# A change to a kernel

A Trainium2 kernel in raw Bass. Each change is traced through the code before it is run; then its result is given, and at the end why.

## The inputs

From the reference program:

~~~python
kernel_name = 'mk_flamingo_gated_d1_seqx_r8_4a3878'
~~~

The reference program's inputs, by name, type and shape:

~~~text
x: float32 [16, 128, 128]
ctx_1024: float32 [16, 128, 128]
g_xattn: float32 [1]
g_ffn: float32 [1]
L0_xattn_Wq: float32 [128, 128]
L0_xattn_bq: float32 [128]
L0_xattn_Wk: float32 [128, 128]
L0_xattn_bk: float32 [128]
L0_xattn_Wv: float32 [128, 128]
L0_xattn_bv: float32 [128]
L0_xattn_Wo: float32 [128, 128]
L0_xattn_bo: float32 [128]
L0_ffn_gate_w: float32 [128, 8]
L0_ffn_gate_b: float32 [8]
L0_ffn_w1: float32 [8, 128, 512]
L0_ffn_b1: float32 [8, 512]
L0_ffn_w2: float32 [8, 512, 128]
L0_ffn_b2: float32 [8, 128]
~~~

## The kernel

This version passes the check below. Parts that the changes do not touch are left out, as marked.

~~~python
import numpy as np
import concourse.bass as bass
from concourse import mybir
from contextlib import ExitStack
SEQS, QLEN, D = 16, 128, 128
HEADS, HD = 16, 8
EXPERTS, HID = 8, 512
TOKENS = SEQS * QLEN
P = 128
CHUNK = 4
CT = CHUNK * QLEN
CHUNKS = SEQS // CHUNK
HALF = SEQS // 2
PAIRS = HEADS // 2
TERMS = 6
SLOTS = 8
HALVES = 2
ROWS = 64
MAX_SLOT, MAX_STEP = 6, 32
NPART = 3
VW = HD + 1
VZ = 2 * VW
HC = HID // P
CAP = TOKENS + P
TILES = TOKENS // P + EXPERTS - 1
RW = 2 * D + 1
WROW = HID + HC * D + HC
WARM = 10
EPS = 1e-5
FIRST_PACK = (("wk", D), ("bk", 1), ("wq", D), ("bq", 1), ("ident", P), ("bv", 1))
LATE_PACK = (("wv", D), ("wo", D), ("gate_w", EXPERTS), ("eights", EXPERTS), ("region", EXPERTS), ("upto", EXPERTS * EXPERTS),
             ("tiles_no", TILES), ("token_no", SEQS), ("b2f", D), ("my_expert", 1), ("spare", RW))
HALF_PACK = (("identb", P), ("before", P))
ROW_PACK = (("bo", D), ("gate_b", EXPERTS), ("gates", 2))
TERM_PARTS = {"q": (0, 1, 2, 0, 1, 0), "k": (0, 0, 0, 1, 1, 2)}
def build(nc, io):
    fp32, bf16 = mybir.dt.float32, mybir.dt.bfloat16
    i32, u32 = mybir.dt.int32, mybir.dt.uint32
    ALU, ACT, AX = mybir.AluOpType, mybir.ActivationFunctionType, mybir.AxisListType
    ds = bass.ds
    rows_dram = nc.dram_tensor("rows_dram", [EXPERTS * CAP + P, RW], fp32, kind="Internal").ap()
    with ExitStack() as ctx:
        def sb(name, shape, dt=fp32):
            return ctx.enter_context(nc.sbuf_tensor(name, shape, dt))
        def sem(name):
            return ctx.enter_context(nc.semaphore(name))
# ... lines 47 to 49 left out
        def field(pack, fields, name):
            at = 0
            for n, w in fields:
                if n == name:
                    return packs[pack][:, at:at + w]
                at += w
        wk, bk, wq, bq, ident, bv = (field("first", FIRST_PACK, n) for n, _ in FIRST_PACK)
        (wv, wo, gate_w, eights, region, upto, tiles_no, token_no, b2f, my_expert, spare) = (
            field("late", LATE_PACK, n) for n, _ in LATE_PACK)
        upto = upto.rearrange("p (e f) -> p e f", e=EXPERTS)
        token_no = token_no.bitcast(i32)
        identb, before = (field("half", HALF_PACK, n) for n, _ in HALF_PACK)
# ... lines 62 to 65 left out
        routed = sb("routed", [P, SEQS, RW])
# ... lines 67 to 95 left out
        count = sb("count", [P, EXPERTS])
        rowpos = sb("rowpos", [P, SEQS], u32)
        ntiles_i = sb("ntiles_i", [P, EXPERTS], i32)
        ntiles, ends, adjust = (sb(n, [P, EXPERTS]) for n in ("ntiles", "ends", "adjust"))
        tab8 = sb("tab8", [P, EXPERTS, EXPERTS])
        past = sb("past", [P, TILES, EXPERTS])
        past2 = sb("past2", [P, TILES, EXPERTS])
        tile_e, tile_r = sb("tile_e", [P, TILES]), sb("tile_r", [P, TILES])
        tab = sb("tab", [1, 2 * TILES], i32)
        pad_rows = sb("pad_rows", [1, EXPERTS], i32)
        R = 6
        spaces = {"qst": qst[:, :, :, :].rearrange("p c g t -> p (c g t)").bitcast(fp32), "ctxT": ctxT[:, :]}
        used = {"qst": 0, "ctxT": 0}
        def take(n, place="qst"):
            used[place] += n
            assert used[place] <= spaces[place].shape[-1]
            return spaces[place][:, used[place] - n:used[place]]
        wexp = sb("wexp", [P, EXPERTS, WROW])
        w1cur = [take(HID + HC) for u in range(R)]
        rows = [take(RW) for u in range(R)]
        rowsT = [take(P, "ctxT") for u in range(R)]
        hidT = [take(HC * P).rearrange("p (c t) -> p c t", c=HC) for u in range(R)]
        result = [take(D, "ctxT") for u in range(R)]
        tokens = [sb(f"tokens{u}", [P, 1], i32) for u in range(R)]
        b2r = sb("b2r", [P, D])
        b2p = sb("b2p", [P, D], bf16)
        b2m = sb("b2m", [P, D], bf16)
        pick = sb("pick", [P, TILES], bf16)
        first_pair, second_pair, shifted_pair = (ctx.enter_context(nc.psum_tensor(f"pair{i}", [P, 2 * CT], fp32))
                                                 for i in range(3))
        act_bank, dve_bank = (ctx.enter_context(nc.psum_tensor(f"bank{i}", [P, CT], fp32)) for i in (6, 7))
# ... lines 127 to 138 left out
        s_clear = {n: sem(f"{n}_stack_cleared") for n in "kq"}
        s_ones = sem("ones_ready")
        s_kones = sem("k_ones_loaded")
        s_spare = sem("spare_stored")
        s_rstd = sem("rstd_ready")
        s_shift1 = sem("row_shift_ready")
        s_veps = sem("variance_plus_eps_ready")
# ... lines 146 to 186 left out
        s_rank = sem("ranks_ready")
        s_routed = sem("routed_rows_ready")
        s_scat = sem("routed_rows_scattered")
        s_tab = sem("tile_table_ready")
        s_padrow = sem("pad_rows_ready")
        s_pad = sem("pads_stored")
        s_tile = [sem(f"tile_loaded_{u}") for u in range(R)]
        s_wexp = sem("expert_weights_loaded")
        s_w1 = sem("w1_in_place")
# ... lines 196 to 200 left out
        s_rv = sem("relu_by_dve")
        s_down = sem("expert_out_ready")
# ... lines 203 to 205 left out
            def __init__(self, eng, s):
                self.eng, self.sem, self.n, self.base = eng, s, 0, 0
            def after(self, ins):
                self.n += 1
                ins.then_inc(self.sem, 1)
                self.eng.wait_ge(self.sem, self.base + self.n)
            def loop(self, i, length, since):
                self.base, self.n = since + i * length, 0
        def wait(eng, s, value):
            if not (isinstance(value, int) and value <= 0):
                eng.wait_ge(s, value)
# ... lines 217 to 224 left out
        def pipeline(eng, items, first, ring, one_step, more=None):
            def straight(n):
                one_step(lambda lag: Item(n, lag, ring) if 0 <= n - lag < items else None)
            for n in range(first):
                straight(n)
            with eng.Fori(0, (items - first) // ring) as i:
                for k in range(ring):
                    one_step(lambda lag: Item(first + k, lag, ring, i))
            for n in range(items, items + first):
                straight(n)
                if more:
                    more(n - items)
        LAG_MT, LAG_S2, LAG_PV, LAG_HT, LAG_OUT = 1, 3, 4, 5, 6
        LAG_UP, LAG_DOWN = 1, 2
        ROUTE_BANKS = (4, 7)
        EXPERTS_FIRST = 11
        assert (TILES - EXPERTS_FIRST) % R == 0 and EXPERTS_FIRST >= LAG_DOWN + R - 1
        def attention(one_step, more):
            for n in range(SEQS + LAG_OUT):
                one_step(lambda lag: n - lag if 0 <= n - lag < SEQS else None)
                if n >= SEQS:
                    more(n - SEQS)
        TURNS, SECOND_STATS, SECOND_ROWS = {2: 0, 3: 1, 5: 2}, {0: 0, 1: 1, 3: 2}, {1: 0, 2: 1, 4: 2}
        def chunk(c):
            return slice(c * CHUNK, (c + 1) * CHUNK)
        def experts(eng, one_step):
            pipeline(eng, TILES, EXPERTS_FIRST, R, one_step)
        def experts_straight(one_step):
            for n in range(TILES + LAG_DOWN):
                one_step(lambda lag: Item(n, lag, R) if 0 <= n - lag < TILES else None)
        def tok(u):
            return slice(u * QLEN, (u + 1) * QLEN)
        ALL_STACK = 16 * TERMS
        ALL_W = 16 * 2
        def seq_of(n):
            return n // CHUNK, tok(n % CHUNK)
        def pads(eng, parity):
            for e in range(parity, EXPERTS, 2):
                first = eng.value_load(pad_rows[0:1, e:e + 1], min_val=0, max_val=EXPERTS * CAP)
                eng.dma_start(rows_dram[ds(first, P), :], spare).then_inc(s_pad, 16)
        block = ctx.enter_context(nc.Block())
        @block.sync
        def _(sp):
            for c in range(CHUNKS):
                sp.dma_start(x[:, chunk(c), :], io["x"][:, chunk(c), :]).then_inc(s_xin[c], 16)
            def fill(n, c, k):
                for s in range(TERMS):
                    if TERM_PARTS[n][s] == k:
                        sp.dma_start(stack[n][s:P:SLOTS, c], part[n][c % 2][:, k, :]).then_inc(s_stack[n][c], 16)
            for c in range(CHUNKS):
                for n in "kq":
                    sp.wait_ge(s_clear[n], c + 1)
                    sp.wait_ge(s_high[n], c + 1)
                    fill(n, c, 0)
                    sp.wait_ge(s_mid[n], c + 1)
                    fill(n, c, 1)
                    sp.wait_ge(s_low[n], c + 1)
                    fill(n, c, 2)
                sp.dma_start(kst[MAX_SLOT:P:MAX_STEP, c].rearrange("r g t -> r (g t)"), io["ones"]).then_inc(s_kones, 16)
            for m in range(SEQS):
                c, t = seq_of(m)
                sp.wait_ge(s_mtc, m + 1)
                sp.dma_start(qst[MAX_SLOT:P:MAX_STEP, c, :, t], nmaxT[m % 2][:, :]).then_inc(s_mrow[m % 2], 16)
                if m % 2:
                    e = m // 2
                    sp.dma_start(wexp[:, e, :], io["wexp"][e * P:(e + 1) * P, :]).then_inc(s_wexp, 16)
            sp.wait_ge(s_padrow, 1)
            pads(sp, 0)
            sp.wait_ge(s_pad, 16 * EXPERTS)
            sp.wait_ge(s_spare, 16)
            sp.wait_ge(s_scat, 16 * SEQS)
            sp.wait_ge(s_tab, 1)
            def load_tile(item):
                if t := item(0):
                    first = sp.value_load(tab[0:1, ds(t.no + TILES, 1)], min_val=0, max_val=EXPERTS * CAP)
                    wait(sp, s_res, t.no - R + 1)
                    sp.dma_start(rows[t.u], rows_dram[ds(first, P), :]).then_inc(s_tile[t.u], 16)
            experts(sp, load_tile)
        @block.gpsimd
        def _(pool):
            order = Order(pool, s_pool)
            G = nc.gpsimd
            order.after(G.memset(power[:, :], -0.5))
            for c in range(CHUNKS):
                for n in "kq":
                    G.memset(stack[n][:, c].rearrange("r g t -> r (g t)").bitcast(u32), 0).then_inc(s_clear[n], 1)
                pool.wait_ge(s_veps, c + 1)
                order.after(G.tensor_tensor(rstd[:, chunk(c)], veps[:, chunk(c)], power[:, chunk(c)], ALU.pow))
                G.tensor_tensor(shift[:, chunk(c)], nmean[:, chunk(c)], rstd[:, chunk(c)], ALU.mult).then_inc(s_shift1, 1)
            pool.wait_ge(s_gates, 1)
            pool.wait_ge(s_xn, CHUNKS)
            order.after(G.tensor_tensor(bo, bo, gates[:, 0:1].to_broadcast([P, D]), ALU.mult))
            for c in range(CHUNKS):
                G.tensor_tensor(x[:, chunk(c), :], x[:, chunk(c), :], bo.unsqueeze(1).to_broadcast([P, CHUNK, D]), ALU.add)\
                 .then_inc(s_xb, 1)
            pool.wait_ge(s_w, ALL_W)
            pool.dma_start(rows_dram[EXPERTS * CAP:EXPERTS * CAP + P, :], spare).then_inc(s_spare, 16)
            for c in range(CHUNKS):
                pool.wait_ge(s_veps, CHUNKS + c + 1)
                G.tensor_tensor(rstd[:, chunk(c)], veps[:, chunk(c)], power[:, chunk(c)], ALU.pow).then_inc(s_rstd, 1)
            for c in range(CHUNKS):
                pool.wait_ge(s_routed, c + 1)
                for t in range(c * CHUNK, (c + 1) * CHUNK):
                    pool.indirect_dma_start(rows_dram, bass.IndirectOffsetOnAxis(ap=rowpos[:, t:t + 1], axis=0),
                                            routed[:, t, :], None).then_inc(s_scat, 16)
            for t in range(TILES):
                pool.wait_ge(s_res, t + 1)
                pool.indirect_dma_start(io["out"], bass.IndirectOffsetOnAxis(
                    ap=tokens[t % R][:, :].bitcast(u32), axis=0), result[t % R], None,
                    bounds_check=TOKENS - 1, oob_is_err=False).then_inc(s_out[t % R], 16)
            for u in range(R):
                pool.wait_ge(s_out[u], 16 * len(range(u, TILES, R)))
        @block.scalar
        def _(act):
# ... lines 339 to 352 left out
            def middle(n, c):
                act.wait_ge(s_rest[n], c + 1)
                nc.scalar.activation(part[n][c % 2][:, 1, :], rest[n][:, :], ACT.Copy).then_inc(s_mid[n], 1)
# ... lines 356 to 387 left out
            def one_step(item):
                m, s, v, h = item(LAG_MT), item(LAG_S2), item(LAG_PV), item(LAG_HT)
                for t in range(HALVES):
                    if s is not None:
                        if t == 0:
                            wait(act, s_pv, s - 1)
                        act.wait_ge(s_s2, HALVES * s + t + 1)
                        nc.scalar.activation(probs[s % 2][:, t].rearrange("p h g q -> p (h g q)"), shifted_pair[:, :], ACT.Exp,
                                             scale=HD ** -0.5).then_inc(s_exp, 1)
                    if t == 0:
                        if v is not None:
                            act.wait_ge(s_pv, v + 1)
                        if m is not None:
                            act.wait_ge(s_mt, m + 1)
                        if v is not None:
                            nc.scalar.activation(oT[v % 2][:, :, :], pv_out, ACT.Copy).then_inc(s_ot, 1)
                        if m is not None:
                            wait(act, s_mrow[m % 2], 16 * (m // 2))
                            nc.scalar.activation(nmaxT[m % 2][:, :], max_turned, ACT.Copy).then_inc(s_mtc, 1)
                if h is not None:
                    act.wait_ge(s_ht, h + 1)
                    wait(act, s_wo, h)
                    nc.scalar.activation(headsT[:, :], heads_turned, ACT.Identity, bias=bv).then_inc(s_htc, 1)
            def turned(c):
                act.wait_ge(s_rxt, c + 1)
                nc.scalar.activation(ctxT[:, c * CT:(c + 1) * CT], bank[c][:, :], ACT.Copy).then_inc(s_rxtc, 1)
            def more(n):
                if n in TURNS:
                    turned(TURNS[n])
            attention(one_step, more)
            def gate_exp(h):
                half = slice(h * HALF, (h + 1) * HALF)
                act.wait_ge(s_shift, h + 1)
                nc.scalar.activation(escore[:, half, :], logit[:, half, :], ACT.Exp).then_inc(s_gexp, 1)
            turned(CHUNKS - 1)
            gate_exp(0)
            gate_exp(1)
            act.wait_ge(s_padrow, 1)
            pads(act, 1)
            def expert_step(item):
                if t := item(0):
                    act.wait_ge(s_tt, t.no + 1)
                    wait(act, s_up, t.no - R + 1)
                    nc.scalar.activation(rowsT[t.u], bank[0][:, 0:P], ACT.Copy).then_inc(s_ttc, 1)
                if k := item(LAG_UP):
                    act.wait_ge(s_up, k.no + 1)
                    wait(act, s_down, k.no - R + 1)
                    for c in range(2):
                        ins = nc.scalar.activation(hidT[k.u][:, c, :], bank[1 + k.no2][:, c * P:(c + 1) * P], ACT.Relu,
                                                   bias=w1cur[k.u][:, HID + c:HID + c + 1])
                    ins.then_inc(s_ra, 1)
            experts(act, expert_step)
        @block.vector
        def _(dve):
            order = Order(dve, s_chain)
            V = nc.vector
# ... lines 444 to 494 left out
            def one_step(item):
                q, v, o = item(0), item(LAG_PV), item(LAG_OUT)
                if q is not None:
                    for t in range(HALVES):
                        dve.wait_ge(s_s1, HALVES * q + t + 1)
                        V.reduce_max(smax[q % 2][:, :, CHUNK * t:CHUNK * (t + 1)],
                                     score_pair[t][:, :].rearrange("p (h g k) -> p h g k", h=2, g=CHUNK), axis=AX.X)\
                         .then_inc(s_mx, 1)
                    wait(dve, s_mt, q - 1)
                    dve.wait_ge(s_mx, HALVES * (q + 1))
                    V.tensor_scalar(nmax[q % 2][:, :, 0, :], smax[q % 2][:, :, :], -1.0, None, ALU.mult).then_inc(s_nh, 1)
                    dve.wait_ge(s_nh, q + 1)
                    V.scalar_tensor_tensor(out=nmax[q % 2][:, :, 1, :], in0=smax[q % 2][:, :, :], scalar=-1.0,
                                           in1=nmax[q % 2][:, :, 0, :], op0=ALU.mult, op1=ALU.subtract).then_inc(s_nm, 1)
                if o is not None:
                    dve.wait_ge(s_wo, o + 1)
                if v is not None:
                    dve.wait_ge(s_ott, v + 1)
                    V.reciprocal(rsum[:, :, :], turned[:, :, :, HD]).then_inc(s_rs, 1)
                    dve.wait_ge(s_rs, v + 1)
                    wait(dve, s_ht, v)
                    V.tensor_tensor(heads_out[:, :, :, :], turned[:, :, :, 0:HD],
                                    rsum[:, :, :].unsqueeze(3).to_broadcast([P, PAIRS, 2, HD]), ALU.mult).then_inc(s_norm, 1)
                if o is not None:
                    if o % CHUNK == 0:
                        dve.wait_ge(s_xb, o // CHUNK + 1)
                    V.scalar_tensor_tensor(out=x1[:, o, :], in0=projected, scalar=gates[:, 0:1], in1=x[:, o, :],
                                           op0=ALU.mult, op1=ALU.add).then_inc(s_x1, 1)
            def more(n):
                if n in SECOND_STATS:
                    second_stats(SECOND_STATS[n])
                if n in SECOND_ROWS:
                    second_rows(SECOND_ROWS[n])
# ... lines 528 to 531 left out
            def wide(a):
                return a.unsqueeze(2).to_broadcast(E8)
            def all_rows(a):
                return a.unsqueeze(1).to_broadcast(E8)
# ... lines 536 to 542 left out
            def best(h):
                (_, escore_, score_, _, hit_, _), (r1_, r2_, _, _) = halves(h)
                dve.wait_ge(s_gexp, h + 1)
                order.after(V.reduce_sum(r1_, escore_, axis=AX.X))
                order.after(V.reciprocal(r2_, r1_))
                order.after(V.tensor_tensor(score_, escore_, wide(r2_), ALU.mult))
                order.after(V.reduce_max(r1_, score_, axis=AX.X))
                order.after(V.tensor_tensor(hit_, score_, wide(r1_), ALU.is_equal))
                order.after(V.tensor_tensor(hit_, hit_, all_rows(eights), ALU.mult))
                order.after(V.reduce_max(r2_, hit_, axis=AX.X))
                order.after(V.tensor_tensor(hit_, all_rows(eights), wide(r2_), ALU.is_equal))
            def choose(h):
                (_, _, score_, score2_, hit_, chosen_), (r1_, r2_, r3_, r4_) = halves(h)
                half = slice(h * HALF, (h + 1) * HALF)
                order.after(V.scalar_tensor_tensor(out=score2_, in0=hit_, scalar=-2.0, in1=score_, op0=ALU.mult, op1=ALU.add))
                order.after(V.reduce_max(r3_, score2_, axis=AX.X))
                order.after(V.tensor_tensor(hit_, score2_, wide(r3_), ALU.is_equal))
                order.after(V.tensor_tensor(hit_, hit_, all_rows(eights), ALU.mult))
                order.after(V.reduce_max(r4_, hit_, axis=AX.X))
                order.after(V.tensor_tensor(r4_, r4_, r2_, ALU.subtract))
                order.after(V.tensor_scalar(r4_, r4_, 0.0, None, ALU.min))
                order.after(V.scalar_tensor_tensor(out=r4_, in0=r3_, scalar=0.0, in1=r4_, op0=ALU.is_gt, op1=ALU.mult))
                order.after(V.tensor_tensor(r2_, r2_, r4_, ALU.add))
                order.after(V.tensor_tensor(chosen_, all_rows(eights), wide(r2_), ALU.is_equal))
                V.tensor_copy(chosenb[:, half, :], chosen_).then_inc(s_oh, 1)
                order.after(V.tensor_tensor(hit_, chosen_, score_, ALU.mult))
                order.after(V.reduce_sum(weight[:, half], hit_, axis=AX.X))
                weigh(2 * h)
                dve.wait_ge(s_rank, h + 1)
                ranks = bank[ROUTE_BANKS[h]][:, 256:256 + (HALF + 1) * EXPERTS].rearrange("p (t e) -> p t e", e=EXPERTS)
                order.after(V.tensor_tensor(hit_, ranks[:, 0:HALF, :], all_rows(region), ALU.add))
                if h == 1:
                    V.tensor_tensor(pad_rows[:, :], region[0:1, :], ranks[0:1, HALF, :], ALU.add).then_inc(s_padrow, 1)
                    V.tensor_copy(count[:, :], ranks[:, HALF, :])
                order.after(V.tensor_tensor(hit_, hit_, chosen_, ALU.mult))
                order.after(V.reduce_sum(r1_, hit_, axis=AX.X))
                V.tensor_copy(rowpos[:, half], r1_).then_inc(s_routed, 1)
                weigh(2 * h + 1).then_inc(s_routed, 1)
# ... lines 581 to 594 left out
            V.tensor_copy(b2p[parts3[1], :], b2m[parts3[1], :])
            V.tensor_tensor(b2p[parts3[2], :], b2r[parts3[2], :], b2m[parts3[2], :], ALU.subtract).then_inc(s_b2, 1)
            shift_logits(1)
            best(1)
            choose(1)
            dve.wait_ge(s_routed, CHUNKS)
            order.after(V.tensor_scalar(ntiles_i[:, :], count[:, :], float(P - 1), None, ALU.add))
            order.after(V.tensor_scalar(ntiles_i[:, :], ntiles_i[:, :], 7, None, ALU.arith_shift_right))
            order.after(V.tensor_copy(ntiles[:, :], ntiles_i[:, :]))
            E88 = [P, EXPERTS, EXPERTS]
            order.after(V.tensor_tensor(tab8[:, :, :], upto, ntiles[:, :].unsqueeze(1).to_broadcast(E88), ALU.mult))
            order.after(V.reduce_sum(ends[:, :], tab8[:, :, :], axis=AX.X))
            ET = [P, TILES, EXPERTS]
            order.after(V.tensor_scalar(adjust[:, :], ntiles[:, :], -float(P), float(CAP), ALU.mult, ALU.add))
            order.after(V.tensor_tensor(past[:, :, :], ends[:, :].unsqueeze(1).to_broadcast(ET),
                                        tiles_no.unsqueeze(2).to_broadcast(ET), ALU.is_le))
            order.after(V.reduce_sum(tile_e[:, :], past[:, :, :], axis=AX.X))
            order.after(V.tensor_tensor(past2[:, :, :], past[:, :, :], adjust[:, :].unsqueeze(1).to_broadcast(ET), ALU.mult))
            order.after(V.reduce_sum(tile_r[:, :], past2[:, :, :], axis=AX.X))
            order.after(V.scalar_tensor_tensor(out=tile_r[:, :], in0=tiles_no[:, :], scalar=float(P), in1=tile_r[:, :],
                                               op0=ALU.mult, op1=ALU.add))
            order.after(V.tensor_scalar(tile_e[:, :], tile_e[:, :], float(EXPERTS - 1), None, ALU.min))
            V.tensor_scalar(pick[:, :], tile_e[:, :], my_expert, None, ALU.is_equal)
            V.tensor_scalar(tab[:, 0:TILES], tile_e[0:1, :], float(EXPERTS - 1), None, ALU.min)
            V.tensor_scalar(tab[:, TILES:2 * TILES], tile_r[0:1, :], float(EXPERTS * CAP), None, ALU.min).then_inc(s_tab, 1)
            dve.wait_ge(s_wexp, 16 * EXPERTS)
            dve.wait_ge(s_tab, 1)
            def expert_step(item):
                if t := item(0):
                    e = dve.value_load(tab[0:1, ds(t.no, 1)], min_val=0, max_val=EXPERTS - 1)
                    wait(dve, s_down, t.no - R + 1)
                    wait(dve, s_rv, t.no - R + 1)
                    V.tensor_copy(w1cur[t.u], wexp[:, ds(e, 1), HC * D:WROW].rearrange("p a w -> p (a w)")).then_inc(s_w1, 1)
                if k := item(LAG_UP):
                    dve.wait_ge(s_up, k.no + 1)
                    dve.wait_ge(s_w1, k.no + 1)
                    for c in range(2, HC):
                        ins = V.tensor_scalar(hidT[k.u][:, c, :], bank[3 + k.no2][:, (c - 2) * P:(c - 1) * P],
                                              w1cur[k.u][:, HID + c:HID + c + 1], 0.0, ALU.add, ALU.max)
                    ins.then_inc(s_rv, 1)
                if d := item(LAG_DOWN):
                    dve.wait_ge(s_down, d.no + 1)
                    wait(dve, s_out[d.u], 16 * d.lap)
                    V.tensor_copy(tokens[d.u][:, :], rows[d.u][:, 2 * D:RW].bitcast(i32))
                    V.scalar_tensor_tensor(out=result[d.u], in0=bank[5 + d.no2][:, 0:D], scalar=gates[:, 1:2],
                                           in1=rows[d.u][:, 0:D], op0=ALU.mult, op1=ALU.add).then_inc(s_res, 1)
            experts(dve, expert_step)
        @block.tensor
        def _(pe):
            M = nc.tensor.matmul
            def at(view):
                return view.rearrange("r c t -> r (c t)")
# ... lines 647 to 671 left out
            def rows64(hp):
                return slice(ROWS * hp, ROWS * (hp + 1))
# ... lines 674 to 743 left out
            def gate(h):
                pe.wait_ge(s_exp, HALVES * SEQS)
                pe.wait_ge(s_x1, SEQS)
                for b in range(h * HALF, (h + 1) * HALF):
                    if b % CHUNK == 0:
                        pe.wait_ge(s_rxtc, b // CHUNK + 1)
                    k = b - h * HALF
                    ins = M(bank[ROUTE_BANKS[h]][:, k * EXPERTS:(k + 1) * EXPERTS], ctxT[:, b * P:(b + 1) * P], gate_w,
                            start=True, stop=True)
                ins.then_inc(s_gate, 1)
            def rank(h):
                pe.wait_ge(s_oh, h + 1)
                width = HALF + h
                ranks = bank[ROUTE_BANKS[h]][:, 256:256 + width * EXPERTS].rearrange("p (t e) -> p t e", e=EXPERTS)
                earlier = SEQS if h else HALF - 1
                M(ranks, before, chosenb[:, h * HALF:h * HALF + width, :], start=True, stop=False)
                for b in range(earlier):
                    k = max(b + 1 - h * HALF, 0)
                    ins = M(ranks[:, k:, :], onesb[:, :], chosenb[:, b:b + 1, :].to_broadcast([P, width - k, EXPERTS]),
                            start=False, stop=b == earlier - 1)
                ins.then_inc(s_rank, 1)
            def more(n):
                if n in TURNS:
                    turn(TURNS[n])
# ... lines 768 to 770 left out
            rank(0)
            gate(1)
            rank(1)
            pe.wait_ge(s_tab, 1)
            pe.wait_ge(s_wexp, 16 * EXPERTS)
            pe.wait_ge(s_b2, 1)
            def expert_step(item):
                if t := item(0):
                    pe.wait_ge(s_tile[t.u], 16 * (t.lap + 1))
                    wait(pe, s_ttc, t.no)
                    nc.tensor.transpose(bank[0][:, 0:P], rows[t.u][:, D:2 * D], ident).then_inc(s_tt, 1)
                if k := item(LAG_UP):
                    pe.wait_ge(s_ttc, k.no + 1)
                    pe.wait_ge(s_w1, k.no + 1)
                    wait(pe, s_ra, k.no - 1)
                    wait(pe, s_rv, k.no - 1)
                    for c in range(HC):
                        out = bank[(1 if c < 2 else 3) + k.no2][:, c % 2 * P:(c % 2 + 1) * P]
                        ins = M(out, w1cur[k.u][:, c * P:(c + 1) * P], rowsT[k.u], start=True, stop=True)
                    ins.then_inc(s_up, 1)
                if d := item(LAG_DOWN):
                    e = pe.value_load(tab[0:1, ds(d.no, 1)], min_val=0, max_val=EXPERTS - 1)
                    wait(pe, s_res, d.no - 1)
                    out = bank[5 + d.no2][:, 0:D]
                    M(out, pick[:, ds(d.no, 1)].to_broadcast([P, P]), b2p[:, :], start=True, stop=False)
                    pe.wait_ge(s_ra, d.no + 1)
                    pe.wait_ge(s_rv, d.no + 1)
                    for c in range(HC):
                        ins = M(out, hidT[d.u][:, c, :], wexp[:, ds(e, 1), c * D:(c + 1) * D].rearrange("p a d -> p (a d)"),
                                start=False, stop=c == HC - 1)
                    ins.then_inc(s_down, 1)
            experts_straight(expert_step)
def kernel(x, ctx_1024, g_xattn, g_ffn, L0_xattn_Wq, L0_xattn_bq, L0_xattn_Wk, L0_xattn_bk, L0_xattn_Wv, L0_xattn_bv,
           L0_xattn_Wo, L0_xattn_bo, L0_ffn_gate_w, L0_ffn_gate_b, L0_ffn_w1, L0_ffn_b1, L0_ffn_w2, L0_ffn_b2):
    import concourse.bacc as bacc
    from concourse.bass_utils import run_bass_kernel_spmd
    import ml_dtypes
    a = {k: np.asarray(v) for k, v in dict(
        x=x, ctx=ctx_1024, wq=L0_xattn_Wq, bq=L0_xattn_bq, wk=L0_xattn_Wk, bk=L0_xattn_bk, wv=L0_xattn_Wv,
        bv=L0_xattn_bv, wo=L0_xattn_Wo, bo=L0_xattn_bo, gw=L0_ffn_gate_w, gb=L0_ffn_gate_b, w1=L0_ffn_w1,
        b1=L0_ffn_b1, w2=L0_ffn_w2, b2=L0_ffn_b2, gx=g_xattn, gf=g_ffn).items()}
    def by_parity(w):
        return w.reshape(PAIRS, 2, HD, -1).transpose(1, 2, 0, 3).reshape(D, -1)
    f, e = np.float32, np.arange(EXPERTS)
    spare = np.zeros((P, RW), f)
    spare[:, 2 * D] = np.full(P, TOKENS, np.int32).view(f)
    b2f, mine = np.zeros((P, D), f), np.full((P, 1), -1, f)
    for k in range(NPART):
        b2f[32 * k:32 * k + EXPERTS], mine[32 * k:32 * k + EXPERTS, 0] = a["b2"], e
    values = {
        "wq": by_parity(a["wq"]).T, "wk": by_parity(a["wk"]).T, "wv": a["wv"].T, "wo": a["wo"].T,
        "bq": by_parity(a["bq"]), "bk": by_parity(a["bk"]), "bv": a["bv"][:, None], "bo": a["bo"][None],
        "gates": np.concatenate([a["gx"], a["gf"]])[None], "gate_w": a["gw"], "gate_b": a["gb"][None],
        "b2f": b2f, "my_expert": mine, "ident": np.eye(P, dtype=f), "identb": np.eye(P, dtype=ml_dtypes.bfloat16),
        "before": np.triu(np.ones((P, P)), 1).astype(ml_dtypes.bfloat16),
        "eights": np.tile((EXPERTS - e).astype(f), (P, 1)), "region": np.tile((e * CAP).astype(f), (P, 1)),
        "upto": np.tile((e[None, :] <= e[:, None]).astype(f).reshape(1, -1), (P, 1)),
        "tiles_no": np.tile(np.arange(TILES, dtype=f), (P, 1)),
        "token_no": (np.arange(SEQS)[None, :] * P + np.arange(P)[:, None]).astype(np.int32).view(f),
        "spare": spare,
    }
    arrays = {
        **{n: np.concatenate([values[k] for k, _ in fields], axis=1)
           for n, fields in (("first", FIRST_PACK), ("late", LATE_PACK), ("half", HALF_PACK), ("row", ROW_PACK))},
        "ones": np.ones((4, PAIRS * CT), ml_dtypes.bfloat16),
        "x": a["x"].transpose(1, 0, 2), "ctxT": a["ctx"].transpose(2, 0, 1).reshape(D, TOKENS),
        "wexp": np.concatenate([a["w2"].reshape(EXPERTS, HC, P, D).transpose(0, 2, 1, 3).reshape(EXPERTS, P, HC * D), a["w1"],
                                a["b1"].reshape(EXPERTS, HC, P).transpose(0, 2, 1)], axis=2).reshape(EXPERTS * P, WROW),
    }
    nc = bacc.Bacc("TRN2", target_bir_lowering=False, num_devices=1)
    io, feed = {}, {}
    for name, v in arrays.items():
        v = np.ascontiguousarray(v)
        feed[f"in_{name}"] = v
        io[name] = nc.dram_tensor(f"in_{name}", v.shape, mybir.dt.from_np(v.dtype), kind="ExternalInput").ap()
    io["out"] = nc.dram_tensor("out", [TOKENS, D], mybir.dt.float32, kind="ExternalOutput").ap()
    build(nc, io)
    r = run_bass_kernel_spmd(nc, [feed], core_ids=[0])
    return r.results[0]["out"].reshape(SEQS, QLEN, D)
~~~

## The check

Each version is built for the chip and then run in the instruction-level simulator with its race detector on. The run must end, and the outputs must be finite and agree with the reference within bounds. A version can fail by a data race, a semaphore race, a deadlock, NaN or inf, wrong values, a read of memory that it has not written, or a refusal by the build. The simulator fills memory that was never written with NaN and refuses most reads of bytes that still belong to an earlier tile. The race detector takes semaphore waits and drains, with what follows from them, as order. Queue order serves between TensorE's matmuls and transposes, except in the row-tile case below; on another engine it does not order a compute instruction's write after an earlier compute instruction's read, whatever the distance. It also counts as data races, when nothing orders them, two engines on one PSUM bank and 32-partition quadrant, reads included; two matmuls from different row tiles of one tiling mode into one bank and quadrant; and two Pool instructions in which different Q7 cores both read or both write the same 16 partitions, the cores being counted from each operand's start partition. A wait on an engine's compute instruction covers its earlier compute instructions. Most reads of SBUF or PSUM bytes last written under another tensor's name are refused, padding included.

## Change 1, to the kernel above

~~~diff
--- before.py
+++ after.py
@@ -23,13 +23,14 @@
 HC = HID // P
 CAP = TOKENS + P
 TILES = TOKENS // P + EXPERTS - 1
+MORE = TILES - EXPERTS
 RW = 2 * D + 1
 WROW = HID + HC * D + HC
 WARM = 10
 EPS = 1e-5
 FIRST_PACK = (("wk", D), ("bk", 1), ("wq", D), ("bq", 1), ("ident", P), ("bv", 1))
 LATE_PACK = (("wv", D), ("wo", D), ("gate_w", EXPERTS), ("eights", EXPERTS), ("region", EXPERTS), ("upto", EXPERTS * EXPERTS),
-             ("tiles_no", TILES), ("token_no", SEQS), ("b2f", D), ("my_expert", 1), ("spare", RW))
+             ("slots_no", MORE), ("experts_no", EXPERTS), ("token_no", SEQS), ("b2f", D), ("my_expert", 1), ("spare", RW))
 HALF_PACK = (("identb", P), ("before", P))
 ROW_PACK = (("bo", D), ("gate_b", EXPERTS), ("gates", 2))
 TERM_PARTS = {"q": (0, 1, 2, 0, 1, 0), "k": (0, 0, 0, 1, 1, 2)}
@@ -54,7 +55,7 @@
                     return packs[pack][:, at:at + w]
                 at += w
         wk, bk, wq, bq, ident, bv = (field("first", FIRST_PACK, n) for n, _ in FIRST_PACK)
-        (wv, wo, gate_w, eights, region, upto, tiles_no, token_no, b2f, my_expert, spare) = (
+        (wv, wo, gate_w, eights, region, upto, slots_no, experts_no, token_no, b2f, my_expert, spare) = (
             field("late", LATE_PACK, n) for n, _ in LATE_PACK)
         upto = upto.rearrange("p (e f) -> p e f", e=EXPERTS)
         token_no = token_no.bitcast(i32)
@@ -98,10 +99,10 @@
         ntiles_i = sb("ntiles_i", [P, EXPERTS], i32)
         ntiles, ends, adjust = (sb(n, [P, EXPERTS]) for n in ("ntiles", "ends", "adjust"))
         tab8 = sb("tab8", [P, EXPERTS, EXPERTS])
-        past = sb("past", [P, TILES, EXPERTS])
-        past2 = sb("past2", [P, TILES, EXPERTS])
-        tile_e, tile_r = sb("tile_e", [P, TILES]), sb("tile_r", [P, TILES])
-        tab = sb("tab", [1, 2 * TILES], i32)
+        past = sb("past", [P, MORE, EXPERTS])
+        past2 = sb("past2", [P, MORE, EXPERTS])
+        tile_e, tile_r = (sb(n, [P, MORE]) for n in ("tile_e", "tile_r"))
+        tab = sb("tab", [1, 2 * MORE], i32)
         pad_rows = sb("pad_rows", [1, EXPERTS], i32)
         R = 6
         spaces = {"qst": qst[:, :, :, :].rearrange("p c g t -> p (c g t)").bitcast(fp32), "ctxT": ctxT[:, :]}
@@ -120,7 +121,8 @@
         b2r = sb("b2r", [P, D])
         b2p = sb("b2p", [P, D], bf16)
         b2m = sb("b2m", [P, D], bf16)
-        pick = sb("pick", [P, TILES], bf16)
+        pick = sb("pick", [P, MORE], bf16)
+        first_pick = sb("first_pick", [P, EXPERTS], bf16)
         first_pair, second_pair, shifted_pair = (ctx.enter_context(nc.psum_tensor(f"pair{i}", [P, 2 * CT], fp32))
                                                  for i in range(3))
         act_bank, dve_bank = (ctx.enter_context(nc.psum_tensor(f"bank{i}", [P, CT], fp32)) for i in (6, 7))
@@ -187,6 +189,7 @@
         s_rank = sem("ranks_ready")
         s_routed = sem("routed_rows_ready")
         s_scat = sem("routed_rows_scattered")
+        s_pick = sem("first_slots_bias_chosen")
         s_tab = sem("tile_table_ready")
         s_padrow = sem("pad_rows_ready")
         s_pad = sem("pads_stored")
@@ -237,8 +240,6 @@
         LAG_MT, LAG_S2, LAG_PV, LAG_HT, LAG_OUT = 1, 3, 4, 5, 6
         LAG_UP, LAG_DOWN = 1, 2
         ROUTE_BANKS = (4, 7)
-        EXPERTS_FIRST = 11
-        assert (TILES - EXPERTS_FIRST) % R == 0 and EXPERTS_FIRST >= LAG_DOWN + R - 1
         def attention(one_step, more):
             for n in range(SEQS + LAG_OUT):
                 one_step(lambda lag: n - lag if 0 <= n - lag < SEQS else None)
@@ -247,21 +248,19 @@
         TURNS, SECOND_STATS, SECOND_ROWS = {2: 0, 3: 1, 5: 2}, {0: 0, 1: 1, 3: 2}, {1: 0, 2: 1, 4: 2}
         def chunk(c):
             return slice(c * CHUNK, (c + 1) * CHUNK)
-        def experts(eng, one_step):
-            pipeline(eng, TILES, EXPERTS_FIRST, R, one_step)
-        def experts_straight(one_step):
+        def experts(one_step, more=None):
             for n in range(TILES + LAG_DOWN):
                 one_step(lambda lag: Item(n, lag, R) if 0 <= n - lag < TILES else None)
+                if more:
+                    more(n)
+        def first_weights(k):
+            return wexp[:, k.no, HC * D:WROW] if k.no < EXPERTS else w1cur[k.u]
         def tok(u):
             return slice(u * QLEN, (u + 1) * QLEN)
         ALL_STACK = 16 * TERMS
         ALL_W = 16 * 2
         def seq_of(n):
             return n // CHUNK, tok(n % CHUNK)
-        def pads(eng, parity):
-            for e in range(parity, EXPERTS, 2):
-                first = eng.value_load(pad_rows[0:1, e:e + 1], min_val=0, max_val=EXPERTS * CAP)
-                eng.dma_start(rows_dram[ds(first, P), :], spare).then_inc(s_pad, 16)
         block = ctx.enter_context(nc.Block())
         @block.sync
         def _(sp):
@@ -288,18 +287,26 @@
                 if m % 2:
                     e = m // 2
                     sp.dma_start(wexp[:, e, :], io["wexp"][e * P:(e + 1) * P, :]).then_inc(s_wexp, 16)
-            sp.wait_ge(s_padrow, 1)
-            pads(sp, 0)
-            sp.wait_ge(s_pad, 16 * EXPERTS)
-            sp.wait_ge(s_spare, 16)
             sp.wait_ge(s_scat, 16 * SEQS)
-            sp.wait_ge(s_tab, 1)
+            def pads():
+                sp.wait_ge(s_padrow, 1)
+                for e in range(EXPERTS):
+                    first = sp.value_load(pad_rows[0:1, e:e + 1], min_val=0, max_val=EXPERTS * CAP)
+                    sp.dma_start(rows_dram[ds(first, P), :], spare).then_inc(s_pad, 16)
             def load_tile(item):
                 if t := item(0):
-                    first = sp.value_load(tab[0:1, ds(t.no + TILES, 1)], min_val=0, max_val=EXPERTS * CAP)
+                    first = t.no * CAP
+                    if t.no == R:
+                        pads()
+                    if t.no >= EXPERTS:
+                        if t.no == EXPERTS:
+                            sp.wait_ge(s_pad, 16 * EXPERTS)
+                            sp.wait_ge(s_tab, 1)
+                        first = sp.value_load(tab[0:1, MORE + t.no - EXPERTS:MORE + t.no - EXPERTS + 1], min_val=0,
+                                              max_val=EXPERTS * CAP)
                     wait(sp, s_res, t.no - R + 1)
                     sp.dma_start(rows[t.u], rows_dram[ds(first, P), :]).then_inc(s_tile[t.u], 16)
-            experts(sp, load_tile)
+            experts(load_tile)
         @block.gpsimd
         def _(pool):
             order = Order(pool, s_pool)
@@ -318,7 +325,9 @@
                 G.tensor_tensor(x[:, chunk(c), :], x[:, chunk(c), :], bo.unsqueeze(1).to_broadcast([P, CHUNK, D]), ALU.add)\
                  .then_inc(s_xb, 1)
             pool.wait_ge(s_w, ALL_W)
-            pool.dma_start(rows_dram[EXPERTS * CAP:EXPERTS * CAP + P, :], spare).then_inc(s_spare, 16)
+            for e in range(EXPERTS + 1):
+                pool.dma_start(rows_dram[e * CAP:e * CAP + P, :], spare).then_inc(s_spare, 16)
+            pool.wait_ge(s_spare, 16 * (EXPERTS + 1))
             for c in range(CHUNKS):
                 pool.wait_ge(s_veps, CHUNKS + c + 1)
                 G.tensor_tensor(rstd[:, chunk(c)], veps[:, chunk(c)], power[:, chunk(c)], ALU.pow).then_inc(s_rstd, 1)
@@ -422,8 +431,6 @@
             turned(CHUNKS - 1)
             gate_exp(0)
             gate_exp(1)
-            act.wait_ge(s_padrow, 1)
-            pads(act, 1)
             def expert_step(item):
                 if t := item(0):
                     act.wait_ge(s_tt, t.no + 1)
@@ -434,9 +441,9 @@
                     wait(act, s_down, k.no - R + 1)
                     for c in range(2):
                         ins = nc.scalar.activation(hidT[k.u][:, c, :], bank[1 + k.no2][:, c * P:(c + 1) * P], ACT.Relu,
-                                                   bias=w1cur[k.u][:, HID + c:HID + c + 1])
+                                                   bias=first_weights(k)[:, HID + c:HID + c + 1])
                     ins.then_inc(s_ra, 1)
-            experts(act, expert_step)
+            experts(expert_step)
         @block.vector
         def _(dve):
             order = Order(dve, s_chain)
@@ -572,8 +579,9 @@
                 ranks = bank[ROUTE_BANKS[h]][:, 256:256 + (HALF + 1) * EXPERTS].rearrange("p (t e) -> p t e", e=EXPERTS)
                 order.after(V.tensor_tensor(hit_, ranks[:, 0:HALF, :], all_rows(region), ALU.add))
                 if h == 1:
-                    V.tensor_tensor(pad_rows[:, :], region[0:1, :], ranks[0:1, HALF, :], ALU.add).then_inc(s_padrow, 1)
-                    V.tensor_copy(count[:, :], ranks[:, HALF, :])
+                    order.after(V.tensor_copy(count[:, :], ranks[:, HALF, :]))
+                    V.scalar_tensor_tensor(out=pad_rows[:, :], in0=count[0:1, :], scalar=float(P), in1=region[0:1, :], op0=ALU.max,
+                                           op1=ALU.add).then_inc(s_padrow, 1)
                 order.after(V.tensor_tensor(hit_, hit_, chosen_, ALU.mult))
                 order.after(V.reduce_sum(r1_, hit_, axis=AX.X))
                 V.tensor_copy(rowpos[:, half], r1_).then_inc(s_routed, 1)
@@ -598,39 +606,48 @@
             best(1)
             choose(1)
             dve.wait_ge(s_routed, CHUNKS)
-            order.after(V.tensor_scalar(ntiles_i[:, :], count[:, :], float(P - 1), None, ALU.add))
-            order.after(V.tensor_scalar(ntiles_i[:, :], ntiles_i[:, :], 7, None, ALU.arith_shift_right))
-            order.after(V.tensor_copy(ntiles[:, :], ntiles_i[:, :]))
             E88 = [P, EXPERTS, EXPERTS]
-            order.after(V.tensor_tensor(tab8[:, :, :], upto, ntiles[:, :].unsqueeze(1).to_broadcast(E88), ALU.mult))
-            order.after(V.reduce_sum(ends[:, :], tab8[:, :, :], axis=AX.X))
-            ET = [P, TILES, EXPERTS]
-            order.after(V.tensor_scalar(adjust[:, :], ntiles[:, :], -float(P), float(CAP), ALU.mult, ALU.add))
-            order.after(V.tensor_tensor(past[:, :, :], ends[:, :].unsqueeze(1).to_broadcast(ET),
-                                        tiles_no.unsqueeze(2).to_broadcast(ET), ALU.is_le))
-            order.after(V.reduce_sum(tile_e[:, :], past[:, :, :], axis=AX.X))
-            order.after(V.tensor_tensor(past2[:, :, :], past[:, :, :], adjust[:, :].unsqueeze(1).to_broadcast(ET), ALU.mult))
-            order.after(V.reduce_sum(tile_r[:, :], past2[:, :, :], axis=AX.X))
-            order.after(V.scalar_tensor_tensor(out=tile_r[:, :], in0=tiles_no[:, :], scalar=float(P), in1=tile_r[:, :],
-                                               op0=ALU.mult, op1=ALU.add))
-            order.after(V.tensor_scalar(tile_e[:, :], tile_e[:, :], float(EXPERTS - 1), None, ALU.min))
-            V.tensor_scalar(pick[:, :], tile_e[:, :], my_expert, None, ALU.is_equal)
-            V.tensor_scalar(tab[:, 0:TILES], tile_e[0:1, :], float(EXPERTS - 1), None, ALU.min)
-            V.tensor_scalar(tab[:, TILES:2 * TILES], tile_r[0:1, :], float(EXPERTS * CAP), None, ALU.min).then_inc(s_tab, 1)
+            ET = [P, MORE, EXPERTS]
+            V.tensor_scalar(first_pick[:, :], experts_no, my_expert, None, ALU.is_equal).then_inc(s_pick, 1)
+            def more_tiles(n):
+                if n == 1:
+                    order.after(V.tensor_scalar(ntiles_i[:, :], count[:, :], float(P - 1), None, ALU.add))
+                    order.after(V.tensor_scalar(ntiles_i[:, :], ntiles_i[:, :], 7, None, ALU.arith_shift_right))
+                    order.after(V.tensor_scalar(ntiles[:, :], ntiles_i[:, :], -1.0, 0.0, ALU.add, ALU.max))
+                if n == 2:
+                    order.after(V.tensor_tensor(tab8[:, :, :], upto, ntiles[:, :].unsqueeze(1).to_broadcast(E88), ALU.mult))
+                    order.after(V.reduce_sum(ends[:, :], tab8[:, :, :], axis=AX.X))
+                    order.after(V.tensor_scalar(adjust[:, :], ntiles[:, :], -float(P), float(CAP), ALU.mult, ALU.add))
+                if n == 3:
+                    order.after(V.tensor_tensor(past[:, :, :], ends[:, :].unsqueeze(1).to_broadcast(ET),
+                                                slots_no.unsqueeze(2).to_broadcast(ET), ALU.is_lt))
+                    order.after(V.reduce_sum(tile_e[:, :], past[:, :, :], axis=AX.X))
+                    order.after(V.tensor_tensor(past2[:, :, :], past[:, :, :], adjust[:, :].unsqueeze(1).to_broadcast(ET),
+                                                ALU.mult))
+                if n == 4:
+                    order.after(V.reduce_sum(tile_r[:, :], past2[:, :, :], axis=AX.X))
+                    order.after(V.tensor_scalar(tile_e[:, :], tile_e[:, :], float(EXPERTS - 1), None, ALU.min))
+                    order.after(V.scalar_tensor_tensor(out=tile_r[:, :], in0=slots_no[:, :], scalar=float(P), in1=tile_r[:, :],
+                                                       op0=ALU.mult, op1=ALU.add))
+                    V.tensor_scalar(pick[:, :], tile_e[:, :], my_expert, None, ALU.is_equal)
+                    V.tensor_scalar(tab[:, 0:MORE], tile_e[0:1, :], float(EXPERTS - 1), None, ALU.min)
+                    V.tensor_scalar(tab[:, MORE:2 * MORE], tile_r[0:1, :], float(EXPERTS * CAP), None, ALU.min).then_inc(s_tab, 1)
             dve.wait_ge(s_wexp, 16 * EXPERTS)
-            dve.wait_ge(s_tab, 1)
             def expert_step(item):
                 if t := item(0):
-                    e = dve.value_load(tab[0:1, ds(t.no, 1)], min_val=0, max_val=EXPERTS - 1)
-                    wait(dve, s_down, t.no - R + 1)
-                    wait(dve, s_rv, t.no - R + 1)
-                    V.tensor_copy(w1cur[t.u], wexp[:, ds(e, 1), HC * D:WROW].rearrange("p a w -> p (a w)")).then_inc(s_w1, 1)
+                    if t.no >= EXPERTS:
+                        if t.no == EXPERTS:
+                            dve.wait_ge(s_tab, 1)
+                        e = dve.value_load(tab[0:1, t.no - EXPERTS:t.no - EXPERTS + 1], min_val=0, max_val=EXPERTS - 1)
+                        wait(dve, s_down, t.no - R + 1)
+                        wait(dve, s_rv, t.no - R + 1)
+                        V.tensor_copy(w1cur[t.u], wexp[:, ds(e, 1), HC * D:WROW].rearrange("p a w -> p (a w)")).then_inc(s_w1, 1)
                 if k := item(LAG_UP):
                     dve.wait_ge(s_up, k.no + 1)
-                    dve.wait_ge(s_w1, k.no + 1)
+                    wait(dve, s_w1, k.no + 1 - EXPERTS)
                     for c in range(2, HC):
                         ins = V.tensor_scalar(hidT[k.u][:, c, :], bank[3 + k.no2][:, (c - 2) * P:(c - 1) * P],
-                                              w1cur[k.u][:, HID + c:HID + c + 1], 0.0, ALU.add, ALU.max)
+                                              first_weights(k)[:, HID + c:HID + c + 1], 0.0, ALU.add, ALU.max)
                     ins.then_inc(s_rv, 1)
                 if d := item(LAG_DOWN):
                     dve.wait_ge(s_down, d.no + 1)
@@ -638,7 +655,7 @@
                     V.tensor_copy(tokens[d.u][:, :], rows[d.u][:, 2 * D:RW].bitcast(i32))
                     V.scalar_tensor_tensor(out=result[d.u], in0=bank[5 + d.no2][:, 0:D], scalar=gates[:, 1:2],
                                            in1=rows[d.u][:, 0:D], op0=ALU.mult, op1=ALU.add).then_inc(s_res, 1)
-            experts(dve, expert_step)
+            experts(expert_step, more_tiles)
         @block.tensor
         def _(pe):
             M = nc.tensor.matmul
@@ -771,7 +788,7 @@
             rank(0)
             gate(1)
             rank(1)
-            pe.wait_ge(s_tab, 1)
+            pe.wait_ge(s_pick, 1)
             pe.wait_ge(s_wexp, 16 * EXPERTS)
             pe.wait_ge(s_b2, 1)
             def expert_step(item):
@@ -781,25 +798,33 @@
                     nc.tensor.transpose(bank[0][:, 0:P], rows[t.u][:, D:2 * D], ident).then_inc(s_tt, 1)
                 if k := item(LAG_UP):
                     pe.wait_ge(s_ttc, k.no + 1)
-                    pe.wait_ge(s_w1, k.no + 1)
+                    wait(pe, s_w1, k.no + 1 - EXPERTS)
                     wait(pe, s_ra, k.no - 1)
                     wait(pe, s_rv, k.no - 1)
                     for c in range(HC):
                         out = bank[(1 if c < 2 else 3) + k.no2][:, c % 2 * P:(c % 2 + 1) * P]
-                        ins = M(out, w1cur[k.u][:, c * P:(c + 1) * P], rowsT[k.u], start=True, stop=True)
+                        ins = M(out, first_weights(k)[:, c * P:(c + 1) * P], rowsT[k.u], start=True, stop=True)
                     ins.then_inc(s_up, 1)
                 if d := item(LAG_DOWN):
-                    e = pe.value_load(tab[0:1, ds(d.no, 1)], min_val=0, max_val=EXPERTS - 1)
+                    if d.no < EXPERTS:
+                        w2, choice = wexp[:, d.no, 0:HC * D], first_pick[:, d.no:d.no + 1]
+                    else:
+                        k = d.no - EXPERTS
+                        if k == 0:
+                            pe.wait_ge(s_tab, 1)
+                        e = pe.value_load(tab[0:1, k:k + 1], min_val=0, max_val=EXPERTS - 1)
+                        w2 = wexp[:, ds(e, 1), 0:HC * D].rearrange("p a d -> p (a d)")
+                        choice = pick[:, k:k + 1]
                     wait(pe, s_res, d.no - 1)
                     out = bank[5 + d.no2][:, 0:D]
-                    M(out, pick[:, ds(d.no, 1)].to_broadcast([P, P]), b2p[:, :], start=True, stop=False)
+                    M(out, choice.to_broadcast([P, P]), b2p[:, :], start=True, stop=False)
                     pe.wait_ge(s_ra, d.no + 1)
                     pe.wait_ge(s_rv, d.no + 1)
                     for c in range(HC):
-                        ins = M(out, hidT[d.u][:, c, :], wexp[:, ds(e, 1), c * D:(c + 1) * D].rearrange("p a d -> p (a d)"),
+                        ins = M(out, hidT[d.u][:, c, :], w2[:, c * D:(c + 1) * D],
                                 start=False, stop=c == HC - 1)
                     ins.then_inc(s_down, 1)
-            experts_straight(expert_step)
+            experts(expert_step)
 def kernel(x, ctx_1024, g_xattn, g_ffn, L0_xattn_Wq, L0_xattn_bq, L0_xattn_Wk, L0_xattn_bk, L0_xattn_Wv, L0_xattn_bv,
            L0_xattn_Wo, L0_xattn_bo, L0_ffn_gate_w, L0_ffn_gate_b, L0_ffn_w1, L0_ffn_b1, L0_ffn_w2, L0_ffn_b2):
     import concourse.bacc as bacc
@@ -825,7 +850,8 @@
         "before": np.triu(np.ones((P, P)), 1).astype(ml_dtypes.bfloat16),
         "eights": np.tile((EXPERTS - e).astype(f), (P, 1)), "region": np.tile((e * CAP).astype(f), (P, 1)),
         "upto": np.tile((e[None, :] <= e[:, None]).astype(f).reshape(1, -1), (P, 1)),
-        "tiles_no": np.tile(np.arange(TILES, dtype=f), (P, 1)),
+        "slots_no": np.tile(np.arange(1, MORE + 1, dtype=f), (P, 1)),
+        "experts_no": np.tile(e.astype(f), (P, 1)),
         "token_no": (np.arange(SEQS)[None, :] * P + np.arange(P)[:, None]).astype(np.int32).view(f),
         "spare": spare,
     }
~~~

### Trace

1. Hunks in order.
- Constants: `MORE = TILES - EXPERTS`. TILES = 16 + 8 - 1 = 23, so MORE = 15. `tiles_no` (23 columns) becomes `slots_no` (15) plus `experts_no` (8).
- Buffers: `past`, `past2`, `tile_e`, `tile_r`, `pick` shrink to 15; `tab` becomes [1, 30]; `first_pick` [P, 8] bf16 is new; semaphore `s_pick` is new.
- Loops: `experts` is now fully unrolled on SP, ACT, DVE and PE, with `more` after each step; `first_weights` is new; the shared `pads` goes.
- SP: waits only for `s_scat` first; static row for tiles 0..7; `pads()` at tile 6; `s_pad` and `s_tab` waits at tile 8.
- Pool: nine spare stores, then a wait for `s_spare` at 144.
- ACT: no pads; bias from `first_weights`.
- DVE: `count` first, `pad_rows` from max(count, 128); table spread over `more_tiles(1..4)`; `w1cur` copied only for tiles 8 and up.
- PE: waits `s_pick`; tiles 0..7 read `wexp` and `first_pick` directly; tile 8 and up use `tab`.
- Host: `slots_no` = 1..15, `experts_no` = 0..7.

2. Pack layout. The old field took 23 columns and the new two take 15 + 8 = 23, so later fields keep their offsets. Both are filled in `values` in the same P-row form. `field` and the host concatenation both walk LATE_PACK, so the names match.

3. Is every row of a first tile written? Tile e < 8 reads rows e*2176 to e*2176+127. Pool stores `spare` there for e = 0..7, and at 8*2176 = 17408, the last 128 rows. The `pool.wait_ge(s_spare, 16 * (EXPERTS + 1))` is met only by all nine DMAs, 144, and stands before every scatter. Thus a scatter overwrites spare rows only after they land. The Trainium skill (DMA page) says that the full completion count is what orders two DMAs, and this wait uses it. `spare` itself is covered by the retained `pool.wait_ge(s_w, ALL_W)`.

4. SP no longer waits for `s_spare`. Does tile 0, or a clamped tile at 17408, read unordered bytes? SP waits `s_scat` at 256, all scatters; each was issued after Pool passed 144. The order follows transitively.

5. Pads. `pad_rows` = max(count, 128) + e*2176. With count 40: rows 128..255. With count 300: rows 300..427, and the last tile ends at 384, so it is complete. With count 2048: rows 2048..2175, ending exactly at the next region. Pads are issued after all scatters. They are unordered with loads of tiles 0..5 in flight and with tiles 6 and 7, but those touch offsets 0..127 of each region while pads start at 128 or later. Tile 8 waits `s_pad` at 128 = 8 DMAs, the total, all from SP. Disjoint or ordered.

6. `pad_rows` operands: `count` is copied from PSUM under `order.after`, which waits for completion, then the fused op reads two SBUF fp32 operands on partition 0 and writes i32. Values stay below 2^24. SP's `s_padrow` wait precedes its value_load. Legal and ordered.

7. Table arithmetic. `ntiles` = max(ceil(count/128) - 1, 0). Count 0: (127 >> 7) - 1 = -1, clamped to 0. Count 128: 255 >> 7 = 1, so 0 extras. Count 129: 1 extra. Example extras [1, 0, 2, ...], ends [1, 1, 3, ...]. Slot 1: no end < 1, so expert 0, row 128. Slot 2: ends 1 and 1 are past, expert 2, row 256 + (2176 - 128) + 2176 = 4480 = 2*2176 + 128. Correct. Slot 3: 4608, the next tile. After the last extra, all eight are past: row = 17408 + 128*(s - ends7), clamped to 17408, spare rows; expert clamped to 7. The most extras: at most 23 tiles in total, so 15. The last column read is 15 + 22 - 8 = 29, inside 30.

8. Table timing and deadlock. DVE runs `expert_step` n = 4 (tiles k = 3, d = 2), then `more_tiles(4)` increments `s_tab`. Does anything needed up to there wait for `s_tab`? SP loads tiles 0..7 without it; tile 6 needs `s_res` 1 and tile 7 needs 2. PE needs it only at d.no = 8. DVE at n = 4 needs `s_up` 4 and `s_down` 3, which depend on tiles 0..3. No cycle. At n = 8 DVE waits for its own earlier increment. Each in-place or chained table op sits in `order.after`; `pick` and the first half of `tab` precede the incrementing instruction on DVE, and the check lets that wait cover them.

9. `s_w1` counts. DVE increments first at t.no = 8. PE and DVE wait k.no + 1 - 8: nothing for k = 7, 1 for k = 8, 15 for k = 22; 15 increments exist. Slot reuse: t.no = 14 overwrites slot 2 after `s_down` 9, so tile 8's down product is done; PE took `s_ra` 9 before it, so ACT's bias read is done too.

10. The DVE `s_down` wait now vanishes for t.no < 8. It also protected `hidT`: k.no = 6 at n = 7 rewrites slot 0, last read by PE's down product of tile 0. Is there another wait? At n = 6, d.no = 4 did `dve.wait_ge(s_down, 5)`. For k.no = 7 the preceding step waited 6. At least 2 is needed, so DVE is covered; ACT keeps `wait(act, s_down, k.no - R + 1)`. This closes by DVE's own preceding output step.

11. Who orders the direct `wexp` reads? PE waits `s_wexp` at 128, DVE does too, and ACT reads its bias only after `s_up`, which PE increments after that wait. The view `wexp[:, k.no, HC * D:WROW]` is 516 wide, weights 0..511 and biases 512..515, like `w1cur`. The w2 view covers columns 0..511 in both branches.

12. PE starts earlier, at `s_pick`. `first_pick` is written after `choose(1)` and the `s_routed` wait, so DVE's reads of route banks 4 and 7 are complete. Expert banks are 0..6; ACT's read of bank 3 in `turned(3)` is behind `s_rxtc` 4, which PE's gate waited for. ACT's first access waits for `s_tt`. Banks 1+no2 and 3+no2 are reused under `s_ra`/`s_rv` at k.no - 1, and 5+no2 under `s_res` at d.no - 1. No collision arises.

13. SP's load into `rows` (space of `qst`) loses the `s_tab` wait. `s_scat` 256 needs `s_routed` 4, which needs `s_rank` 2, which PE issued after all attention products. The attention readers are done. Later reuse has `s_res` t.no - 5, kept; result and tokens keep `s_out`. Names remain `qst` and `ctxT` views.

14. Removed ACT waits only guarded its pads. Straight Items have integer numbers, as the PE loop already used; reassigning `k` in PE's down branch comes after its last use as an Item. Item's `__init__` is left out; the straight form is unchanged. The unrolled value_loads are 15 on DVE and PE and 23 on SP, no more than PE's 23 in the passing form.

15. Weighing: no fault was met. The riskiest new accesses are the first-tile loads beside unordered pad stores, closed by `op0=ALU.max` with `float(P)`, and the `hidT` rewrite at k.no = 6, closed by `dve.wait_ge(s_down, d.no + 1)` one step earlier. The forecast is a pass, with small doubt for builder limits in the unrolled code.

Verdict before the run: it passes the check (chance of passing: 88 in 100).

### Result

The version passed the check.

## Why change 1 passed

A near version read memory that it had not written, or went out of bounds:

~~~text
RuntimeError: Attempt to read data for DRAM tensor rows_dram accessed memory that's uninitialized
~~~

From that version to this one (the hunks that bear on the fault; 11 others are left out):

~~~diff
--- before.py
+++ after.py
@@ -287,14 +289,22 @@
                     sp.dma_start(wexp[:, e, :], io["wexp"][e * P:(e + 1) * P, :]).then_inc(s_wexp, 16)
             sp.wait_ge(s_scat, 16 * SEQS)
+            def pads():
+                sp.wait_ge(s_padrow, 1)
+                for e in range(EXPERTS):
+                    first = sp.value_load(pad_rows[0:1, e:e + 1], min_val=0, max_val=EXPERTS * CAP)
+                    sp.dma_start(rows_dram[ds(first, P), :], spare).then_inc(s_pad, 16)
             def load_tile(item):
                 if t := item(0):
                     first = t.no * CAP
+                    if t.no == R:
+                        pads()
                     if t.no >= EXPERTS:
                         if t.no == EXPERTS:
+                            sp.wait_ge(s_pad, 16 * EXPERTS)
                             sp.wait_ge(s_tab, 1)
                         first = sp.value_load(tab[0:1, MORE + t.no - EXPERTS:MORE + t.no - EXPERTS + 1], min_val=0,
                                               max_val=EXPERTS * CAP)
                     wait(sp, s_res, t.no - R + 1)
-                    sp.dma_start(rows[t.u].bitcast(i32), rows_dram[ds(first, P), :]).then_inc(s_tile[t.u], 16)
+                    sp.dma_start(rows[t.u], rows_dram[ds(first, P), :]).then_inc(s_tile[t.u], 16)
             experts(load_tile)
         @block.gpsimd
@@ -316,4 +326,7 @@
                  .then_inc(s_xb, 1)
             pool.wait_ge(s_w, ALL_W)
+            for e in range(EXPERTS + 1):
+                pool.dma_start(rows_dram[e * CAP:e * CAP + P, :], spare).then_inc(s_spare, 16)
+            pool.wait_ge(s_spare, 16 * (EXPERTS + 1))
             for c in range(CHUNKS):
                 pool.wait_ge(s_veps, CHUNKS + c + 1)
@@ -567,5 +580,7 @@
                 order.after(V.tensor_tensor(hit_, ranks[:, 0:HALF, :], all_rows(region), ALU.add))
                 if h == 1:
-                    V.tensor_copy(count[:, :], ranks[:, HALF, :])
+                    order.after(V.tensor_copy(count[:, :], ranks[:, HALF, :]))
+                    V.scalar_tensor_tensor(out=pad_rows[:, :], in0=count[0:1, :], scalar=float(P), in1=region[0:1, :], op0=ALU.max,
+                                           op1=ALU.add).then_inc(s_padrow, 1)
                 order.after(V.tensor_tensor(hit_, hit_, chosen_, ALU.mult))
                 order.after(V.reduce_sum(r1_, hit_, axis=AX.X))
@@ -652,6 +653,5 @@
                     dve.wait_ge(s_down, d.no + 1)
                     wait(dve, s_out[d.u], 16 * d.lap)
-                    V.scalar_tensor_tensor(out=tokens[d.u][:, :], in0=rows[d.u][:, 2 * D:RW].bitcast(i32), scalar=2 ** 30 - 1,
-                                           in1=beyond[:, d.no:d.no + 1], op0=ALU.bitwise_and, op1=ALU.bitwise_or)
+                    V.tensor_copy(tokens[d.u][:, :], rows[d.u][:, 2 * D:RW].bitcast(i32))
                     V.scalar_tensor_tensor(out=result[d.u], in0=bank[5 + d.no2][:, 0:D], scalar=gates[:, 1:2],
                                            in1=rows[d.u][:, 0:D], op0=ALU.mult, op1=ALU.add).then_inc(s_res, 1)
~~~

Each expert's first slot now reads rows `t.no * CAP` to +127 whatever the count. That is the easiest place to break: with 40 tokens, scatters write rows 0..39 only. The loop `for e in range(EXPERTS + 1)` stores `spare` over the first 128 rows of all eight regions and over rows 17408..17535. `pool.wait_ge(s_spare, 16 * (EXPERTS + 1))`, at 144, comes before every scatter, so real rows land last. For counts above 128, `pads()` fills from the count onward: 300 gives 300..427, and the third tile ends at 383. Tile 8 waits for `s_pad` at 128.

The near version has neither these stores nor the pads. It loads the same 128-row blocks and masks only the token index afterwards, through `beyond`. The load itself is refused: `rows_dram accessed memory that's uninitialized`. The message names no row. The likely place is tile 0's block, which is loaded first and which nothing writes there if expert 0 has no tokens; a partly filled tile's tail or an unused slot clamped to 17408, unwritten there too, would come later. The rule, that a load of unwritten DRAM rows like this one is refused, comes from the check and the message. The original kernel's single `spare` store at 17408 and count-based pads protected its loads. Whether masking would suffice on a chip: not run.

The trace in hindsight. Step 3 decided it, with step 5 for the later tiles; together they give every loaded row a writer. Step 8 has one false phrase: "which depend on tiles 0..3". In its step n = 4, PE transposes tile 4 before the up product of tile 3, so `s_up` 4 and `s_down` 3 also need tile 4's load. That load waits for no `s_res` (4 - 6 + 1 = -1), so the absence of a cycle stands. Step 5's "the last tile ends at 384" is one too high beside its inclusive 300..427: the last row is 383, and the conclusion stands. The other numbers recount, including 4480, column 29, the 516-wide view and 23 value_loads on SP (8 + 15). Step 14 rests partly on the left-out `__init__`. The result settles the doubt about builder limits in the unrolled code.

To carry over. When fixed-size loads stop depending on the count of valid rows, check that every row of every block, short or unused ones included, has an ordered writer before the load. Masking the result later does not initialise what the load reads.
